# A change to a kernel

A Trainium2 kernel in Tile for eight cores. Each change is traced through the code before it is run; then its result is given, and at the end why.

## The inputs

From the reference program:

~~~python
kernel_name = 'mk_xattn_seq_d1_seqx_r2_1ab7d9'
_drawn_inputs = setup_float32
def setup_float32(seed: int=0):
    np.random.seed(seed)
    _w = jnp.asarray
    def _rec_inputs():
        import jax
        import jax.numpy as jnp
        _rk = jax.random.key(0)
        x = -0.000125 + 0.9999 * jax.random.normal(jax.random.fold_in(_rk, 1), (4, 1024, 1024), jnp.float32)
        _lenS = 1024 - jax.random.randint(jax.random.fold_in(_rk, 7), (4,), 0, max(1, 1024 // 4) + 1, jnp.int32)
        _lenS2 = 2048 - jax.random.randint(jax.random.fold_in(_rk, 8), (4,), 0, max(1, 2048 // 4) + 1, jnp.int32)
        _ctx_1024P = jax.random.normal(jax.random.fold_in(_rk, 11), (4, 16, 512), jnp.float32)
        _ctx_1024c = jax.random.dirichlet(jax.random.fold_in(_rk, 511), 0.3 * jnp.ones((16,), jnp.float32), (4, 2048))
        _ctx_1024t = jnp.einsum('bsk,bkd->bsd', _ctx_1024c, _ctx_1024P)
        _ctx_1024t = _ctx_1024t * jax.lax.rsqrt(jnp.mean(jnp.square(_ctx_1024t)) + 1e-12) * 0.953939
        ctx_1024 = 4.13588e-05 + 0.999923 * (_ctx_1024t + 0.3 * jax.random.normal(jax.random.fold_in(_rk, 611), (4, 2048, 512), jnp.float32))
        return (x, ctx_1024)
    x, ctx_1024 = _rec_inputs()
    def _L0_xattn_setup():
        import jax, jax.numpy as jnp
        import numpy as np
        EPS = 1e-06
        def _rmsnorm(x, w):
            var = jnp.mean(jnp.square(x), axis=-1, keepdims=True)
            return x * jax.lax.rsqrt(var + EPS) * w
        key = jax.random.key(0)
        ks = jax.random.split(key, 6)
        B, N, M = (4, 2048, 1024)
        d_model, memory_dim = (1024, 512)
        hidden_states = jax.random.normal(ks[0], (B, N, d_model), dtype=jnp.float32)
        memory = jax.random.normal(ks[1], (B, M, memory_dim), dtype=jnp.float32)
        W_mem = jax.random.normal(ks[2], (d_model, memory_dim), dtype=jnp.float32) / np.sqrt(memory_dim)
        W_gate = jax.random.normal(ks[3], (d_model, 2 * d_model), dtype=jnp.float32) / np.sqrt(2 * d_model)
        b_gate = jax.random.normal(ks[4], (d_model,), dtype=jnp.float32) * 0.01
        norm_w = jnp.ones((d_model,), dtype=jnp.float32)
        return {'hidden_states': hidden_states, 'memory': memory, 'W_mem': W_mem, 'W_gate': W_gate, 'b_gate': b_gate, 'norm_w': norm_w}
    _L0_xattn_all = _L0_xattn_setup()
    _L0_xattn_in = {k: v for k, v in _L0_xattn_all.items() if k in ('W_mem', 'W_gate', 'b_gate', 'norm_w')}
    del _L0_xattn_all
    return {'x': x, 'ctx_1024': ctx_1024, 'L0_xattn_W_mem': _L0_xattn_in['W_mem'], 'L0_xattn_W_gate': _L0_xattn_in['W_gate'], 'L0_xattn_b_gate': _L0_xattn_in['b_gate'], 'L0_xattn_norm_w': _L0_xattn_in['norm_w']}
def setup_float32(seed=0):
    import zlib
    import numpy as np
    out = dict(_drawn_inputs(seed))
    spreads = {'L0_xattn_norm_w': (1.0, 0.2)}
    factors = {'L0_xattn_b_gate': 50.71}
    for name, (base, spread) in spreads.items():
        noise = np.random.default_rng([zlib.crc32(name.encode()), seed]).standard_normal(out[name].shape)
        drawn = base * np.exp(spread * noise) if base else spread * noise
        out[name] = jnp.asarray(drawn.astype(out[name].dtype))
    for name, factor in factors.items():
        out[name] = (out[name] * factor).astype(out[name].dtype)
    return out
def setup_inputs():
    return {k: jnp.asarray(v).astype(jnp.bfloat16) for k, v in setup_float32(0).items()}
~~~

## The kernel

This version passes the check below.

~~~python
import contextlib
import itertools
import concourse.bass as bass
from concourse import mybir
from concourse.libnrt import PhysicalAddress, get_dma_mask_from_physical, logical_to_physical_core_id
BF = mybir.dt.bfloat16
F32 = mybir.dt.float32
ACT = mybir.ActivationFunctionType
ALU = mybir.AluOpType
AX = mybir.AxisListType
ENG = mybir.EngineType
def input_shard_spec():
    return {
        "x": (("core_a", "core_b"), "hbm", None),
        "ctx_1024": (("core_a", "core_b"), None, None),
    }
def kernel(tc, ins, outs):
    nc = tc.nc
    x, ctx = ins["x"], ins["ctx_1024"]
    wm, wg = ins["L0_xattn_W_mem"], ins["L0_xattn_W_gate"]
    bg, nw = ins["L0_xattn_b_gate"], ins["L0_xattn_norm_w"]
    out = outs[0]
    groups = [list(range(8))]
    with contextlib.ExitStack() as es:
        es.enter_context(nc.allow_non_contiguous_dma(reason="row broadcast"))
        big = es.enter_context(tc.tile_pool(name="big", bufs=1))
        work = es.enter_context(tc.tile_pool(name="work", bufs=2))
        small = es.enter_context(tc.tile_pool(name="small", bufs=4))
        ps = es.enter_context(tc.tile_pool(name="ps", bufs=3, space=bass.MemoryType.PSUM))
        es.enter_context(tc.manual_schedule(engines={ENG.PE, ENG.SP, ENG.Pool, ENG.DVE, ENG.Activation}))
        warm = big.tile([128, 512], BF, name="warm")
        nc.vector.memset(warm[:], 0.0)
        wps = ps.tile([128, 512], F32, name="wps", tag="t", bufs=2)
        for i in range(7):
            nc.tensor.matmul(wps[:], lhsT=warm[:, :128], rhs=warm[:], start=True, stop=True)
        mhalf = big.tile([128, 1], F32, name="mhalf")
        nc.gpsimd.memset(mhalf[:], -0.5)
        Wm = big.tile([128, 8, 512], BF, name="Wm")
        XT = big.tile([128, 8, 512], BF, name="XT")
        cT = big.tile([128, 4, 2048], BF, name="cT", tag="A")
        cN = big.tile([128, 16, 512], BF, name="cN")
        WmT = big.tile([128, 4, 1024], BF, name="WmT")
        WgT = big.tile([128, 8, 1024], BF, name="WgT")
        WsT = big.tile([128, 8, 128], BF, name="WsT")
        xN = big.tile([128, 4, 1024], BF, name="xN")
        nwb = big.tile([128, 1024], BF, name="nwb")
        bgb = big.tile([128, 1024], BF, name="bgb")
        Gm = big.tile([128, 4, 128], BF, name="Gm")
        GT = big.tile([128, 8, 4, 128], BF, name="GT")
        QT = big.tile([128, 4, 512], BF, name="QT")
        Pall = big.tile([128, 4, 2048], BF, name="Pall", tag="B")
        P = [Pall[:, i, :] for i in range(4)]
        PT = [big.tile([128, 16, 256], BF, name=f"PT{i}") for i in range(2)]
        CT = [big.tile([128, 4, 256], BF, name=f"CT{i}") for i in range(2)]
        wmr = wm.rearrange("(k p) e -> p k e", p=128)
        for a, b in ((0, 1), (1, 2), (2, 4), (4, 6), (6, 8)):
            nc.scalar.dma_start(out=Wm[:, a:b, :], in_=wmr[:, a:b, :])
            nc.sync.dma_start_transpose(out=XT[:, a:b, :], in_=x[0, :, 128 * a:128 * b])
        for c in range(4):
            nc.sync.dma_start_transpose(out=cT[:, :, 512 * c:512 * c + 512], in_=ctx[0, 512 * c:512 * c + 512, :])
        cr = ctx[0].rearrange("(t p) e -> p t e", p=128)
        for i in range(2):
            nc.sync.dma_start(out=cN[:, 8 * i:8 * i + 8, :], in_=cr[:, 8 * i:8 * i + 8, :])
        pid = nc.sync.partition_id()
        nc.sync.dma_start_transpose(out=WsT[:], in_=wg[bass.ds(pid * 128, 128), 1024:2048])
        outv = out[:, :, :].flatten().rearrange("(r q p d) -> q p r d", r=8, q=4, p=128)
        qps = [ps.tile([128, 512], F32, name=f"q{e}", tag="s" if e < 3 else "g", bufs=3) for e in range(4)]
        for k in range(8):
            for e in range(4):
                nc.tensor.matmul(qps[e][:], lhsT=Wm[:, k, 128 * e:128 * e + 128], rhs=XT[:, k, :],
                                 start=(k == 0), stop=(k == 7))
        for e in range(4):
            if e % 2:
                nc.scalar.activation(out=QT[:, e, :], in_=qps[e][:], func=ACT.Copy, scale=1.0 / 32)
            else:
                nc.vector.tensor_scalar(out=QT[:, e, :], in0=qps[e][:], scalar1=1.0 / 32, scalar2=None, op0=ALU.mult)
        nm = [small.tile([128, 4], F32, name=f"nm{i}", bufs=1) for i in range(4)]
        sm = [small.tile([128, 4], F32, name=f"sm{i}", bufs=1) for i in range(4)]
        fac = [small.tile([128, 4], F32, name=f"fac{i}", bufs=1) for i in range(4)]
        turn = itertools.count()
        def scores(qt, c):
            s = ps.tile([128, 512], F32, name="s", tag="sg"[next(turn) % 2], bufs=3)
            for e in range(4):
                nc.tensor.matmul(s[:], lhsT=QT[:, e, 128 * qt:128 * qt + 128], rhs=cT[:, e, 512 * c:512 * c + 512],
                                 start=(e == 0), stop=(e == 3))
            nc.vector.tensor_reduce(out=nm[qt][:, c:c + 1], in_=s[:], axis=AX.X, op=ALU.max, negate=True)
            if c == 3:
                gm = small.tile([128, 1], F32, name="gm")
                nc.vector.tensor_reduce(out=gm[:], in_=nm[qt][:], axis=AX.X, op=ALU.min)
                nc.scalar.activation(out=fac[qt][:], in_=nm[qt][:], func=ACT.Exp, bias=gm[:], scale=-1.0)
            nc.scalar.activation(out=P[qt][:, 512 * c:512 * c + 512], in_=s[:], func=ACT.Exp,
                                 bias=nm[qt][:, c:c + 1], scale=1.0, accum_out=sm[qt][:, c:c + 1])
        def row_factor(qt):
            tt = small.tile([128, 4], F32, name="tt")
            nc.vector.tensor_tensor(out=tt[:], in0=fac[qt][:], in1=sm[qt][:], op=ALU.mult)
            tot = small.tile([128, 1], F32, name="tot")
            nc.vector.tensor_reduce(out=tot[:], in_=tt[:], axis=AX.X, op=ALU.add)
            rec = small.tile([128, 1], F32, name="rec")
            nc.vector.reciprocal(rec[:], tot[:])
            nc.vector.tensor_scalar(out=fac[qt][:], in0=fac[qt][:], scalar1=rec[:], scalar2=None, op0=ALU.mult)
            p = P[qt]
            for c in (0, 1, 2):
                sl = slice(512 * c, 512 * c + 512)
                nc.vector.tensor_scalar(out=p[:, sl], in0=p[:, sl], scalar1=fac[qt][:, c:c + 1], scalar2=None, op0=ALU.mult)
            nc.scalar.activation(out=p[:, 1536:2048], in_=p[:, 1536:2048], func=ACT.Copy, scale=fac[qt][:, 3:4])
        def transpose_p(qt):
            nc.sync.dma_start_transpose(out=PT[qt // 2][:, :, (qt % 2) * 128:(qt % 2) * 128 + 128], in_=P[qt])
        def load_wgt(a, b):
            nc.sync.dma_start_transpose(out=WgT[:, :, a:b], in_=wg[a:b, 0:1024])
        def context(h):
            for eb in range(4):
                cp = ps.tile([128, 256], F32, name="cp", tag="t", bufs=2)
                for m in range(16):
                    nc.tensor.matmul(cp[:], lhsT=cN[:, m, 128 * eb:128 * eb + 128], rhs=PT[h][:, m, :],
                                     start=(m == 0), stop=(m == 15))
                if eb % 2:
                    nc.scalar.copy(out=CT[h][:, eb, :], in_=cp[:])
                else:
                    nc.vector.tensor_copy(out=CT[h][:, eb, :], in_=cp[:])
        for qt, c in ((0, 0), (1, 0), (0, 1), (1, 1), (0, 2), (0, 3), (1, 2)):
            scores(qt, c)
        row_factor(0)
        transpose_p(0)
        scores(1, 3)
        scores(2, 0)
        row_factor(1)
        transpose_p(1)
        nc.sync.dma_start_transpose(out=WmT[:], in_=wm[:, :])
        for qt, c in ((2, 1), (2, 2), (2, 3), (3, 0)):
            scores(qt, c)
        row_factor(2)
        transpose_p(2)
        load_wgt(0, 256)
        for c in (1, 2, 3):
            scores(3, c)
        row_factor(3)
        transpose_p(3)
        load_wgt(256, 512)
        load_wgt(512, 1024)
        nc.sync.dma_start(out=nwb[:], in_=nw[None, :].to_broadcast([128, 1024]))
        nc.sync.dma_start(out=bgb[:], in_=bg[None, :].to_broadcast([128, 1024]))
        gp = ps.tile([128, 4, 128], F32, name="gp", tag="g", bufs=3)
        for e in range(4):
            for k in range(8):
                nc.tensor.matmul(gp[:, e, :], lhsT=Wm[:, k, 128 * e:128 * e + 128], rhs=WsT[:, k, :],
                                 start=(k == 0), stop=(k == 7))
        nc.vector.tensor_copy(out=Gm[:], in_=gp[:])
        context(0)
        O = [big.tile([128, 8, 1024], BF, name=f"O{i}", tag=t) for i, t in enumerate(["A", "B", "C", "D"])]
        with tc.collective(replica_groups=groups, shared_outs=[GT[:]] + [o[:] for o in O], sems=29) as cc:
            inc = cc.remote_dma_broadcast_einops(GT[:], Gm[:], remote_sem=cc.sems[0], repeat="R p e f -> S p R e f")
            cc.wait_inc(cc.sems[0], inc, acquire=[GT[:]])
            nc.gpsimd.dma_start(out=xN[:], in_=x[0].rearrange("(t p) e -> p t e", p=128))
            context(1)
            senders = (1, 3, 5, 4, 7, 2, 6)
            def mm_x(qt, sl, lg):
                for k in range(8):
                    nc.tensor.matmul(lg[:], lhsT=XT[:, k, 128 * qt:128 * qt + 128], rhs=WgT[:, k, sl],
                                     start=(k == 0), stop=False)
            def mm_c(qt, sl, lg):
                h, o = qt // 2, (qt % 2) * 128
                for eb in range(4):
                    nc.tensor.matmul(lg[:], lhsT=CT[h][:, eb, o:o + 128], rhs=GT[:, sl.start // 128:sl.stop // 128, eb, :],
                                     start=False, stop=(eb == 3))
            def mm_m(qt, sl, mc):
                h, o = qt // 2, (qt % 2) * 128
                for eb in range(4):
                    nc.tensor.matmul(mc[:], lhsT=CT[h][:, eb, o:o + 128], rhs=WmT[:, eb, sl],
                                     start=(eb == 0), stop=(eb == 3))
            def gates(qt, splits):
                n = len(splits)
                g = work.tile([128, 1024], F32, name="g")
                ss = small.tile([128, n], F32, name="ss")
                v = small.tile([128, 1], F32, name="v")
                pre = small.tile([128, 1], F32, name="pre")
                sls = [slice(sum(splits[:i]), sum(splits[:i + 1])) for i in range(n)]
                lgs, mcs, th, u, f = {}, {}, {}, {}, {}
                def psum(i):
                    lgs[i] = ps.tile([128, splits[i]], F32, name="lg", tag="s", bufs=3)
                    mcs[i] = ps.tile([128, splits[i]], F32, name="mc", tag="g", bufs=3)
                def front(i):
                    lb = work.tile([128, splits[i]], F32, name="lb")
                    nc.vector.tensor_tensor(out=lb[:], in0=lgs[i][:], in1=bgb[:, sls[i]], op=ALU.add)
                    th[i] = work.tile([128, splits[i]], F32, name="th")
                    nc.scalar.activation(out=th[i][:], in_=lb[:], func=ACT.Tanh, scale=0.5)
                def mix(i):
                    u[i] = work.tile([128, splits[i]], F32, name="u")
                    nc.vector.scalar_tensor_tensor(out=u[i][:], in0=th[i][:], scalar=1.0, in1=mcs[i][:], op0=ALU.add, op1=ALU.mult)
                def residual(i):
                    f[i] = work.tile([128, splits[i]], F32, name="f")
                    nc.vector.scalar_tensor_tensor(out=f[i][:], in0=u[i][:], scalar=0.5, in1=xN[:, qt, sls[i]], op0=ALU.mult, op1=ALU.add)
                def square(i):
                    sq = work.tile([128, splits[i]], BF, name="sq")
                    nc.scalar.activation(out=sq[:], in_=f[i][:], func=ACT.Square, scale=1.0 / 32, accum_out=ss[:, i:i + 1])
                    (nc.vector if i == n - 1 else nc.gpsimd).tensor_tensor(out=g[:, sls[i]], in0=f[i][:], in1=nwb[:, sls[i]], op=ALU.mult)
                def presum(i):
                    if i == 0:
                        nc.vector.tensor_scalar(out=pre[:], in0=ss[:, 0:1], scalar1=1e-6, scalar2=None, op0=ALU.add)
                    else:
                        nc.vector.tensor_tensor(out=pre[:], in0=pre[:], in1=ss[:, i:i + 1], op=ALU.add)
                for i in range(n):
                    psum(i)
                    mm_x(qt, sls[i], lgs[i])
                    if qt or i:
                        mm_c(qt, sls[i], lgs[i])
                        mm_m(qt, sls[i], mcs[i])
                    else:
                        mm_m(qt, sls[i], mcs[i])
                        mm_c(qt, sls[i], lgs[i])
                front(0)
                mix(0)
                residual(0)
                square(0)
                front(1)
                mix(1)
                presum(0)
                if n == 3:
                    front(2)
                    residual(1)
                    square(1)
                    mix(2)
                    residual(2)
                    square(2)
                    presum(1)
                else:
                    residual(1)
                    square(1)
                nc.vector.scalar_tensor_tensor(out=v[:], in0=ss[:, n - 1:n], scalar=1.0, in1=pre[:], op0=ALU.mult, op1=ALU.add)
                rs = small.tile([128, 1], F32, name="rs")
                nc.gpsimd.tensor_tensor(out=rs[:], in0=v[:], in1=mhalf[:], op=ALU.pow)
                y = work.tile([128, 1024], BF, name="y")
                nc.vector.tensor_scalar(out=y[:, 0:640], in0=g[:, 0:640], scalar1=rs[:], scalar2=None, op0=ALU.mult)
                nc.scalar.activation(out=y[:, 640:1024], in_=g[:, 640:1024], func=ACT.Copy, scale=rs[:])
                sem = cc.sems[1 + 7 * qt:8 + 7 * qt]
                for arm in tc.SwitchCoreId([ENG.Pool], n=256):
                    rank = arm.logical % 8
                    ph = logical_to_physical_core_id(arm.logical - rank, arm.node_id_4, trn_type="TRN2")
                    pa = PhysicalAddress.from_phys(ph)
                    if rank:
                        cc.remote_dma(O[qt][:, rank, :], y[:], remote_sem=sem[rank - 1], pid=pa.pnc, routing_id=pa.rid,
                                      dma_engine_mask=get_dma_mask_from_physical(arm.pa.phys, ph))
                    else:
                        for r in senders:
                            mask = get_dma_mask_from_physical(
                                logical_to_physical_core_id(arm.logical + r, arm.node_id_4, trn_type="TRN2"), ph)
                            cc.wait_inc(sem[r - 1], mask.bit_count(), acquire=[O[qt][:, r, :]])
                nc.sync.dma_start(out=outv[qt][:, 0, :], in_=y[:], cond=(pid == 0))
                for r in senders:
                    nc.sync.dma_start(out=outv[qt][:, r, :], in_=O[qt][:, r, :], cond=(pid == 0))
            for qt in range(3):
                gates(qt, [512, 512])
            gates(3, [512, 384, 128])
~~~

## The check

Each version is built for the chip and then run in the instruction-level simulator with its race detector on. The run must end, and the outputs must be finite and agree with the reference within bounds. A version can fail by a data race, a semaphore race, a deadlock, NaN or inf, wrong values, a read of memory that it has not written, or a refusal by the build. The simulator fills memory that was never written with NaN and refuses most reads of bytes that still belong to an earlier tile. Tile gives a tile its slot at its first write; tiles of one tag take their slots in the order in which the code first writes them, while other ready work may be reordered; a deadlock over slots is found when the kernel is built.

## Change 1, to the kernel above

~~~diff
--- before.py
+++ after.py
@@ -35,6 +35,8 @@
             nc.tensor.matmul(wps[:], lhsT=warm[:, :128], rhs=warm[:], start=True, stop=True)
         mhalf = big.tile([128, 1], F32, name="mhalf")
         nc.gpsimd.memset(mhalf[:], -0.5)
+        one = big.tile([1, 128], BF, name="one")
+        nc.gpsimd.memset(one[:], 1.0)
         Wm = big.tile([128, 8, 512], BF, name="Wm")
         XT = big.tile([128, 8, 512], BF, name="XT")
         cT = big.tile([128, 4, 2048], BF, name="cT", tag="A")
@@ -146,13 +148,25 @@
                                  start=(k == 0), stop=(k == 7))
         nc.vector.tensor_copy(out=Gm[:], in_=gp[:])
         context(0)
-        O = [big.tile([128, 8, 1024], BF, name=f"O{i}", tag=t) for i, t in enumerate(["A", "B", "C", "D"])]
-        with tc.collective(replica_groups=groups, shared_outs=[GT[:]] + [o[:] for o in O], sems=29) as cc:
+        O = [big.tile([128, 8, 1024 if i < 3 else 1026], BF, name=f"O{i}", tag=t) for i, t in enumerate(["A", "B", "C", "D"])]
+        GH = big.tile([128, 4, 512], BF, name="GH")
+        nc.gpsimd.memset(GH[:], 0.0)
+        nc.gpsimd.memset(O[3][:], 0.0)
+        apid = nc.scalar.partition_id()
+        with tc.collective(replica_groups=groups, shared_outs=[GT[:], GH[:]] + [o[:] for o in O], sems=33) as cc:
             inc = cc.remote_dma_broadcast_einops(GT[:], Gm[:], remote_sem=cc.sems[0], repeat="R p e f -> S p R e f")
             cc.wait_inc(cc.sems[0], inc, acquire=[GT[:]])
             nc.gpsimd.dma_start(out=xN[:], in_=x[0].rearrange("(t p) e -> p t e", p=128))
             context(1)
-            senders = (1, 3, 5, 4, 7, 2, 6)
+            senders = (1, 2, 4, 5, 6, 3, 7)
+            early = (2, 6, 3, 7)
+            def arms():
+                for arm in tc.SwitchCoreId([ENG.Pool], n=256):
+                    rank = arm.logical % 8
+                    phys = [logical_to_physical_core_id(arm.logical - rank + r, arm.node_id_4, trn_type="TRN2") for r in range(8)]
+                    pa = PhysicalAddress.from_phys(phys[0])
+                    masks = [get_dma_mask_from_physical(p, phys[0]) if r else 0 for r, p in enumerate(phys)]
+                    yield rank, dict(pid=pa.pnc, routing_id=pa.rid, dma_engine_mask=masks[rank]), masks
             def mm_x(qt, sl, lg):
                 for k in range(8):
                     nc.tensor.matmul(lg[:], lhsT=XT[:, k, 128 * qt:128 * qt + 128], rhs=WgT[:, k, sl],
@@ -169,9 +183,10 @@
                                      start=(eb == 0), stop=(eb == 3))
             def gates(qt, splits):
                 n = len(splits)
+                last = n == 3
                 g = work.tile([128, 1024], F32, name="g")
+                gh = work.tile([128, 512], BF, name="gh", bufs=1)
                 ss = small.tile([128, n], F32, name="ss")
-                v = small.tile([128, 1], F32, name="v")
                 pre = small.tile([128, 1], F32, name="pre")
                 sls = [slice(sum(splits[:i]), sum(splits[:i + 1])) for i in range(n)]
                 lgs, mcs, th, u, f = {}, {}, {}, {}, {}
@@ -179,6 +194,10 @@
                     lgs[i] = ps.tile([128, splits[i]], F32, name="lg", tag="s", bufs=3)
                     mcs[i] = ps.tile([128, splits[i]], F32, name="mc", tag="g", bufs=3)
                 def front(i):
+                    if i == 2:
+                        th[i] = work.tile([128, splits[i]], F32, name="th")
+                        nc.scalar.activation(out=th[i][:], in_=lgs[i][:], func=ACT.Tanh, scale=0.5)
+                        return
                     lb = work.tile([128, splits[i]], F32, name="lb")
                     nc.vector.tensor_tensor(out=lb[:], in0=lgs[i][:], in1=bgb[:, sls[i]], op=ALU.add)
                     th[i] = work.tile([128, splits[i]], F32, name="th")
@@ -192,7 +211,8 @@
                 def square(i):
                     sq = work.tile([128, splits[i]], BF, name="sq")
                     nc.scalar.activation(out=sq[:], in_=f[i][:], func=ACT.Square, scale=1.0 / 32, accum_out=ss[:, i:i + 1])
-                    (nc.vector if i == n - 1 else nc.gpsimd).tensor_tensor(out=g[:, sls[i]], in0=f[i][:], in1=nwb[:, sls[i]], op=ALU.mult)
+                    dst = gh[:] if last and i == 0 else g[:, sls[i]]
+                    (nc.vector if i == n - 1 else nc.gpsimd).tensor_tensor(out=dst, in0=f[i][:], in1=nwb[:, sls[i]], op=ALU.mult)
                 def presum(i):
                     if i == 0:
                         nc.vector.tensor_scalar(out=pre[:], in0=ss[:, 0:1], scalar1=1e-6, scalar2=None, op0=ALU.add)
@@ -201,6 +221,8 @@
                 for i in range(n):
                     psum(i)
                     mm_x(qt, sls[i], lgs[i])
+                    if i == 2:
+                        nc.tensor.matmul(lgs[i][:], lhsT=one[:], rhs=bgb[0:1, sls[i]], start=False, stop=False)
                     if qt or i:
                         mm_c(qt, sls[i], lgs[i])
                         mm_m(qt, sls[i], mcs[i])
@@ -211,6 +233,13 @@
                 mix(0)
                 residual(0)
                 square(0)
+                if last:
+                    for rank, kw, masks in arms():
+                        if rank in early:
+                            cc.remote_dma(GH[:, early.index(rank), :], gh[:], remote_sem=cc.sems[29 + early.index(rank)], **kw)
+                        if rank == 0:
+                            for i, r in enumerate(early):
+                                cc.wait_inc(cc.sems[29 + i], masks[r].bit_count(), acquire=[GH[:, i, :]])
                 front(1)
                 mix(1)
                 presum(0)
@@ -225,28 +254,38 @@
                 else:
                     residual(1)
                     square(1)
-                nc.vector.scalar_tensor_tensor(out=v[:], in0=ss[:, n - 1:n], scalar=1.0, in1=pre[:], op0=ALU.mult, op1=ALU.add)
-                rs = small.tile([128, 1], F32, name="rs")
-                nc.gpsimd.tensor_tensor(out=rs[:], in0=v[:], in1=mhalf[:], op=ALU.pow)
-                y = work.tile([128, 1024], BF, name="y")
-                nc.vector.tensor_scalar(out=y[:, 0:640], in0=g[:, 0:640], scalar1=rs[:], scalar2=None, op0=ALU.mult)
-                nc.scalar.activation(out=y[:, 640:1024], in_=g[:, 640:1024], func=ACT.Copy, scale=rs[:])
+                y = work.tile([128, 1026], BF, name="y")
+                rs = y[:, 1024:1026].bitcast(F32)
+                nc.gpsimd.scalar_tensor_tensor(out=rs, in0=ss[:, n - 1:n], scalar=pre[:], in1=mhalf[:], op0=ALU.add, op1=ALU.pow)
+                if last:
+                    nc.vector.tensor_scalar(out=y[:, 0:512], in0=gh[:], scalar1=rs, scalar2=None, op0=ALU.mult)
+                    nc.vector.tensor_scalar(out=y[:, 512:768], in0=g[:, 512:768], scalar1=rs, scalar2=None, op0=ALU.mult)
+                    nc.scalar.activation(out=y[:, 768:1024], in_=g[:, 768:1024], func=ACT.Copy, scale=rs)
+                else:
+                    nc.vector.tensor_scalar(out=y[:, 0:640], in0=g[:, 0:640], scalar1=rs, scalar2=None, op0=ALU.mult)
+                    nc.scalar.activation(out=y[:, 640:1024], in_=g[:, 640:1024], func=ACT.Copy, scale=rs)
                 sem = cc.sems[1 + 7 * qt:8 + 7 * qt]
-                for arm in tc.SwitchCoreId([ENG.Pool], n=256):
-                    rank = arm.logical % 8
-                    ph = logical_to_physical_core_id(arm.logical - rank, arm.node_id_4, trn_type="TRN2")
-                    pa = PhysicalAddress.from_phys(ph)
-                    if rank:
-                        cc.remote_dma(O[qt][:, rank, :], y[:], remote_sem=sem[rank - 1], pid=pa.pnc, routing_id=pa.rid,
-                                      dma_engine_mask=get_dma_mask_from_physical(arm.pa.phys, ph))
+                for rank, kw, masks in arms():
+                    if rank and last and rank in early:
+                        cc.remote_dma(O[qt][:, rank, 512:1026], y[:, 512:1026], remote_sem=sem[rank - 1], **kw)
+                    elif rank:
+                        cc.remote_dma(O[qt][:, rank, 0:1024], y[:, 0:1024], remote_sem=sem[rank - 1], **kw)
                     else:
                         for r in senders:
-                            mask = get_dma_mask_from_physical(
-                                logical_to_physical_core_id(arm.logical + r, arm.node_id_4, trn_type="TRN2"), ph)
-                            cc.wait_inc(sem[r - 1], mask.bit_count(), acquire=[O[qt][:, r, :]])
-                nc.sync.dma_start(out=outv[qt][:, 0, :], in_=y[:], cond=(pid == 0))
-                for r in senders:
-                    nc.sync.dma_start(out=outv[qt][:, r, :], in_=O[qt][:, r, :], cond=(pid == 0))
+                            part = slice(512, 1026) if last and r in early else slice(0, 1024)
+                            cc.wait_inc(sem[r - 1], masks[r].bit_count(), acquire=[O[qt][:, r, part]])
+                if last:
+                    nc.scalar.dma_start(out=outv[qt][:, 0, :], in_=y[:, 0:1024], cond=(apid == 0))
+                    for r in senders:
+                        if r in early:
+                            nc.vector.tensor_scalar(out=O[qt][:, r, 0:512], in0=GH[:, early.index(r), :],
+                                                    scalar1=O[qt][:, r, 1024:1026].bitcast(F32), scalar2=None, op0=ALU.mult)
+                            nc.sync.dma_start(out=outv[qt][:, r, :], in_=O[qt][:, r, 0:1024], cond=(pid == 0))
+                        else:
+                            nc.scalar.dma_start(out=outv[qt][:, r, :], in_=O[qt][:, r, 0:1024], cond=(apid == 0))
+                else:
+                    for r in (0,) + senders:
+                        nc.sync.dma_start(out=outv[qt][:, r, :], in_=O[qt][:, r, 0:1024] if r else y[:, 0:1024], cond=(pid == 0))
             for qt in range(3):
                 gates(qt, [512, 512])
             gates(3, [512, 384, 128])
~~~

### Trace

1. Hunks in order.
 (a) New `one` [1,128] BF, set to 1.0 on Pool.
 (b) `O[3]` (tag D) widens to 1026; new `GH` [128,4,512]; Pool zeroes `GH` and `O[3]`; `apid` is taken on ScalarE; `shared_outs` gains `GH`; sems go 29 to 33; `senders` is reordered; `early` and `arms()` are new.
 (c) `gates` gains `last` and `gh` (bufs=1) and drops `v`.
 (d) `front(2)` reads PSUM `lgs[2]` directly.
 (e) `square(0)` of the last pass writes `gh`.
 (f) A one-row matmul adds the bias into `lgs[2]`.
 (g) A new Pool switch sends `gh` to `GH` on `cc.sems[29..32]`.
 (h) `y` becomes 1026 wide with `rs` as an F32 view of its tail; `y` is scaled from `gh` and `g`.
 (i) Early ranks send columns 512:1026; core 0 scales `GH` on VectorE; output DMAs split between SP and ScalarE.

2. Bias, (d) and (f). Splits [512,384,128] give `sls[2]` = 896:1024. The order in `lgs[2]` is: `mm_x` k=0 with start=True, k=1..7, then `lhsT=one[:]` (K=1, M=128) with `rhs=bgb[0:1, sls[i]]`, then four `mm_c`, the last with stop. Does the bias survive? Only the first matmul has start, so the has_written bits are set and the one-row matmul adds 1·b in fp32. Both operands start at partition 0 and are BF. The K=1 product sits in row group 0, which the 128-row matmuls also use, so it is no separate row tile running beside them. `one` is written by the Pool memset and `bgb` by its DMA. Tanh(0.5·lg) then equals the removed `lb` form. This closes on start=False.

3. PSUM and tags of the last pass. `lg` uses tag "s" with 3 slots and `mc` tag "g" with 3, so trips 0, 1 and 2 fit. `th[2]` reuses the slot of `th[0]`, last read by `mix(0)`, which is issued before `front(2)`. `lb` is written twice only. `gh` is created in all four passes but written only in qt=3, and a slot is taken at first write, so one buffer cannot block.

4. Semaphores. Indices are 0, then 1+7·qt..7+7·qt (qt=3 gives 22..28), then 29..32: 33 in all. Rank 2 posts to 29, 6 to 30, 3 to 31, 7 to 32. Each has one sender and one wait of `masks[r].bit_count()`, where `masks[r]` is computed from sender r to core 0, the same mask that sender passes through `kw`. The old code formed the mask the same way. `masks[0]` is 0, but rank 0 sends nothing. No wait can be met by another increment.

5. Deadlock: core 0's Pool now waits for the four `gh` arrivals before its own `square(1)`. Could a sender need core 0 to advance first? Ranks 2, 6, 3 and 7 compute `square(0)` from local data and the broadcast `GT`, and send; ranks 1, 4 and 5 pass the switch by. Apart from core 0's broadcast into `GT`, which stands before its `gh` waits, no sender waits on anything core 0 does after its collective entry. Core 0's ScalarE and VectorE may stall behind Pool, but no arrival depends on them. The suspicion closes.

6. Memory met by remote writes. Could the zeroing of `GH` or `O[3]` overwrite an arrival? Both memsets stand before `with tc.collective(...)`, whose `shared_outs` names both tiles, so the receiving core's readiness follows them. Early arrivals in `O[3]` cover 512:1026 and VectorE writes 0:512 of the same row: disjoint bytes. The acquires cover `GH[:, i, :]` and `O[3][:, r, 512:1026]`, exactly what the multiply and the output DMA read. On cores 1 to 7 the unconditional multiply reads zeros from the memsets, so no unwritten byte is read. Column range 0:512 is written by that multiply before the SP DMA reads 0:1024.

7. The F32 views. Tail of `y`: byte 2048. Tail of `O[3]` row r: 2052·r+2048; r=2 gives 6152, r=7 gives 16412, all multiples of 4, as the Trainium skill on SBUF requires of an operand start. Two BF elements make one F32, so the scalar is [128,1]. The DMA moves BF to BF without a cast, so the bits stay. A low half could look like a BF NaN pattern in transit; the consumers read it only as F32. Whether a copy is judged on BF values is not shown.

8. `rs`: `scalar_tensor_tensor(in0=ss[:, n-1:n], scalar=pre[:], in1=mhalf, add, pow)` gives (ss+pre)^-0.5. For n=2, pre = ss0+1e-6; for n=3, it is ss0+1e-6+ss1. This equals the old `v` and power. All operands are SBUF, which Pool can reach. That Pool takes this instruction form is not stated by the Trainium skill; its ops are elementwise and the power already ran on Pool.

9. Value coverage in qt=3. `gh` holds columns 0:512 and `g` holds 512:1024 from trips 1 and 2; `g[:, 0:512]` is unwritten and unread. `y` is filled as 0:512, 512:768, 768:1024. Early rows on core 0 are `GH`·rs plus received 512:1024, and the other rows arrive whole. `senders` holds each of 1..7 once. The extra rounding is one BF step on half the columns of some rows, small beside a BF output.

10. Space, bytes per partition.
 Big pool: warm 1024, mhalf 32, one 256, Wm 8192, XT 8192, A 16384, cN 16384, WmT 8192, WgT 16384, WsT 2048, xN 8192, nwb and bgb 4096, Gm 1024, GT 8192, QT 4096, B 16384, PT 16384, CT 4096, C 16384, D 16416, GH 4096. Total 176448.
 Work pool: g 8192, lb/th/u/f 16384, sq 2048, y 4160, gh 1024, or 31808.
 Small pool: twelve singles 384 and six tags of four 768, or 1152.
 The sum is 209408 against about 212992, leaving 3584. It fits, narrowly.

11. Output queues. ScalarE DMAs use `apid`, read on ScalarE; SP DMAs use `pid`. Each `outv[3][:, r, :]` row is written once, so no two DMAs overlap in DRAM. `y` is read at 0:1024 after both writers.

12. No certain fault was met. The riskiest access is core 0's multiply of `GH` by the received F32 tail; `acquire=[GH[:, i, :]]` and the 512:1026 acquire close it. Residual doubts are the Pool instruction form, the narrow space margin and the split F32 bits in a BF copy. The forecast is a pass.

Verdict before the run: it passes the check (chance of passing: 72 in 100).

### Result

The version was refused by the build.

~~~text
ValueError: I-646: Engine Pool is invalid for TensorScalarPtr instruction. Must be DVE. A scalar_tensor_tensor runs only on the Vector engine (DVE), and the compiler refuses the program. Use nc.vector.scalar_tensor_tensor
~~~

## Trying a fix

Message I-646 says that Pool is invalid for TensorScalarPtr and that a scalar_tensor_tensor runs only on DVE. The one such call on Pool is change 1's `nc.gpsimd.scalar_tensor_tensor(out=rs, ...)`, which fuses the add of `pre` with the power `mhalf`. Steps 8 and 12 doubted this form but left it open. The calls in `mix` and `residual` already use `nc.vector`. A repair can supply (ss + pre)^-0.5 in `rs` from forms that the passing kernel built. VectorE can add the two columns as `presum` does, and Pool can keep the `tensor_tensor` power, written straight into the tail of `y`. Moving the fused call to VectorE would rest on a power there, which no printed version has built.

~~~diff
--- before.py
+++ after.py
@@ -257,5 +257,7 @@
                 y = work.tile([128, 1026], BF, name="y")
                 rs = y[:, 1024:1026].bitcast(F32)
-                nc.gpsimd.scalar_tensor_tensor(out=rs, in0=ss[:, n - 1:n], scalar=pre[:], in1=mhalf[:], op0=ALU.add, op1=ALU.pow)
+                v = small.tile([128, 1], F32, name="v")
+                nc.vector.tensor_tensor(out=v[:], in0=ss[:, n - 1:n], in1=pre[:], op=ALU.add)
+                nc.gpsimd.tensor_tensor(out=rs, in0=v[:], in1=mhalf[:], op=ALU.pow)
                 if last:
                     nc.vector.tensor_scalar(out=y[:, 0:512], in0=gh[:], scalar1=rs, scalar2=None, op0=ALU.mult)
~~~

Both replacement forms were built in the passing kernel, and Pool no longer gets a pointer-scalar instruction. The tile `v` returns with four slots, 128 bytes, so step 10's total becomes 209536 of about 212992 and still fits. The build stopped before it reached the split output and the received F32 tail, so a second fault may be hidden there, most likely in how the copied halves of `rs` are judged. That risk looks moderate. Chance of passing: 80 in 100.

The patched version produced NaN or inf.

~~~text
concourse.bass_interp.WorkerFailure: Worker process crashed during simulation: 7 (exit code 1)
Worker 7 raised bass_rust.NonfiniteError: y_2509 has 1 nan elements, 0.0015199416342412452%
~~~

### A second try, on top of the first

The I-646 fault is gone: the build passed, and a fault that it hid now shows. Worker 7 reports 1 NaN element in `y_2509`, a share of 0.00151994 percent, that is, 1 in 65792 or 128·514. This is `y[:, 512:1026]`, which rank 6, a member of `early`, sends in BF. Its last two columns are the halves of the F32 `rs`. The low half holds mantissa bits and reads as a BF NaN when bits 7 to 14 are all ones and bits 0 to 6 are not all zero; step 7 left this open. A repair has to send the factor as finite BF numbers. The rounded `rs` and its rounded remainder do so, and core 0 adds them in F32. One rounded column alone would cost precision.

~~~diff
--- before.py
+++ after.py
@@ -256,8 +256,12 @@
                     square(1)
                 y = work.tile([128, 1026], BF, name="y")
-                rs = y[:, 1024:1026].bitcast(F32)
+                rst = small.tile([128, 1], F32, name="rst")
+                rs = rst[:]
                 v = small.tile([128, 1], F32, name="v")
                 nc.vector.tensor_tensor(out=v[:], in0=ss[:, n - 1:n], in1=pre[:], op=ALU.add)
                 nc.gpsimd.tensor_tensor(out=rs, in0=v[:], in1=mhalf[:], op=ALU.pow)
+                if last:
+                    nc.vector.tensor_copy(out=y[:, 1024:1025], in_=rs)
+                    nc.vector.scalar_tensor_tensor(out=y[:, 1025:1026], in0=y[:, 1024:1025], scalar=-1.0, in1=rs, op0=ALU.mult, op1=ALU.add)
                 if last:
                     nc.vector.tensor_scalar(out=y[:, 0:512], in0=gh[:], scalar1=rs, scalar2=None, op0=ALU.mult)
@@ -281,6 +285,8 @@
                     for r in senders:
                         if r in early:
+                            rf = small.tile([128, 1], F32, name="rf")
+                            nc.vector.tensor_tensor(out=rf[:], in0=O[qt][:, r, 1024:1025], in1=O[qt][:, r, 1025:1026], op=ALU.add)
                             nc.vector.tensor_scalar(out=O[qt][:, r, 0:512], in0=GH[:, early.index(r), :],
-                                                    scalar1=O[qt][:, r, 1024:1026].bitcast(F32), scalar2=None, op0=ALU.mult)
+                                                    scalar1=rf[:], scalar2=None, op0=ALU.mult)
                             nc.sync.dma_start(out=outv[qt][:, r, :], in_=O[qt][:, r, 0:1024], cond=(pid == 0))
                         else:
~~~

Both tail columns are now finite numbers, and their sum misses `rs` by at most about one part in 2^17, far below the BF rounding of the output. The acquire over 512:1026 still covers the new add, and the zeroed rows on cores 1 to 7 stay finite. Tiles `rst` and `rf` add 256 bytes, which gives 209792 of about 212992. The remaining risk is a fault in the split output or its waits, which this run may not have reached. Chance of passing: 86 in 100.

The patched version passed the check.

The last run confirms that the build accepts the patched version and that it passes the check, so every sent value is finite; it was not run on a chip. The two patches together remove both reported faults. The second fault is one of the check: a BF to BF copy without a cast moves the bits unchanged, and every reader of the tail took it as F32, so the second patch satisfies the simulator's test for finite numbers and repairs no wrong value. The second try says that a repair has to send finite BF numbers, which is too strict: by the same rule an F32 column sent through an F32 view would need only a finite F32 number. The patched version gives up the fused sum and power on Pool, so VectorE again forms the sum in every pass. The F32 tail becomes two BF columns, with two further VectorE instructions before the last send and one more add per early row. The changes were not run one by one.

## Why change 1 failed

Two rules decide the case. The first comes from the builder's message: the form `scalar_tensor_tensor` is refused on Pool, whatever its operands, values and memories. The kernel before the change was protected by its split: that form made the sum `v` on `nc.vector`, and Pool did only the `tensor_tensor` power. The build refuses the failing version, so no program exists.

The second rule shows in the first try's run: the simulator judges a sent buffer as numbers of the dtype of its access pattern. A finite F32 number viewed as two BF elements can hold a NaN in its low half. Before the change `y` was 1024 columns of BF results, and `rs` was an F32 tile of its own that was never sent. The patched version keeps `rs` so and sends a rounded part and a remainder, each an ordinary BF number. Their F32 sum on core 0 restores the factor almost exactly.

The trace in hindsight. Step 8 met the deciding line and let it go: "its ops are elementwise and the power already ran on Pool". What had run on Pool was a `tensor_tensor` with `op=ALU.pow`, so legality was carried over from the ALU operation to the instruction form. Step 12 kept it only as a residual doubt.

The printed code gave a strong hint: in the passing kernel every `scalar_tensor_tensor` is issued on `nc.vector`.

Step 7 named the second fault, "A low half could look like a BF NaN pattern in transit", but answered only for the consumers. The first try carried the F32 tail on and left the same question as a risk in its forecast.

Step 5 is also false in saying that Pool "now waits for the four `gh` arrivals before its own `square(1)`". By default `cc.wait_inc` executes nothing; later accesses on core 0 to the acquired slices of `GH` are held. Its conclusion of no deadlock stands.

To carry over. When a change fuses two operations or moves one to Pool, check that this exact instruction form is allowed there; a `tensor_tensor` with pow being accepted on Pool says nothing of `scalar_tensor_tensor`. When F32 bits travel inside a BF tile, ask whether each half is a finite BF number, since the simulator judges the copy by the dtype of its access pattern.
